# A change to a kernel

A Trainium2 kernel in raw Bass. Each change is traced through the code before it is run; then its result is given, and at the end why.

## The inputs

From the reference program:

~~~python
kernel_name = 'mk_adaln_attn_ffn_d1_seqx_r8_4bf9a1'
~~~

The reference program's inputs, by name, type and shape:

~~~text
x: float32 [4, 256, 256]
fside_BxSxS_0: float32 [4, 256, 256]
cond_512: float32 [4, 64]
L0_cond_w: float32 [256]
L0_cond_u: float32 [256]
L0_attn_Wq: float32 [2048, 256]
L0_attn_Wk: float32 [512, 256]
L0_attn_Wv: float32 [512, 256]
L0_attn_Wo: float32 [256, 2048]
L0_attn_q_scale: float32 [128]
L0_attn_k_scale: float32 [128]
L0_cond2_w: float32 [256]
L0_cond2_u: float32 [256]
L0_ffn_gate_w: float32 [64, 256]
L0_ffn_mask_up_w: float32 [8, 256, 8]
L0_ffn_gate_proj_w: float32 [8, 176, 256]
L0_ffn_up_proj_w: float32 [8, 176, 256]
L0_ffn_down_proj_w: float32 [8, 256, 176]
L0_ffn_inv_map: int32 [8, 8]
~~~

## The kernel

This version passes the check below. Parts that the changes do not touch are left out, as marked.

~~~python
import math
from contextlib import ExitStack
import concourse.bass as bass
from concourse import mybir
ALU = mybir.AluOpType
ACT = mybir.ActivationFunctionType
F32 = mybir.dt.float32
F32R = mybir.dt.float32r
I32 = mybir.dt.int32
X = mybir.AxisListType.X
B, T, C = 4, 256, 256
NH, NKV, D = 16, 4, 128
REP = NH // NKV
G, GS, FI = 8, 8, 176
E = G * GS
TOPK = 8
P = 128
CH = C // P
NPAIR, PT_ = 2, 512
TPP = PT_ // P
FT = G * FI // P
EPS = 1e-6
NEG_BIG = -1.0e30
BIG = 3.0e38
NSTAGE, NSLOT, NPS, NBC = 3, 6, 4, 3
KCAP = 30.0
SECOND = 5 * P
HALF_COLS = 6 * P
def table_col(g):
    return g * FI - SECOND * (g // 4)
EXP_CAP = math.exp(KCAP)
ORDERS = {
# ... lines 33 to 43 left out
FFN_ORDERS = {
# ... lines 45 to 49 left out
def first_tile(p, g):
    return 16 * p + 8 * (g // 2) + 2 * (g % 2)
def last_tile(p, g):
    return first_tile(p, g) + 5
def wkv(layer, b):
    return [("wkv", layer, b, k) for k in range(9 if layer == 1 else 7)]
def kv_k(p, half):
    t0 = 2 * half
    return [("K1", p, t0), ("K1", p, t0 + 1), ("K2", p, half), ("K3", p, t0), ("K3", p, t0 + 1)]
START = {
# ... lines 60 to 69 left out
RELEVANT = {
# ... lines 71 to 78 left out
def concerns(engine, st):
    parts = RELEVANT[engine].get(st[0], ())
    return parts is None or st[-1] in parts
NI = 16 * NPAIR
END = NI + 7
def make_plan(engine, order, ffn_order):
# ... lines 85 to 87 left out
    def put(where, i, st):
        if st not in START[engine] and concerns(engine, st):
            where[i].append(st)
# ... lines 91 to 94 left out
    calls = {(1, 1): [0, 0, 0, 0, 0, 0, 0, 0, 0], (1, 2): [3, 4, 4, 4, 4, 6, 6, 7, 7], (1, 3): [7, 8, 8, 8, 10, 11, 12, 12, 12],
             (2, 0): [12, 13, 13, 14, 14, 15, 16], (2, 1): [18, 19, 19, 19, 20, 21, 21],
             (2, 2): [21, 21, 22, 22, 23, 24, 24], (2, 3): [25, 26, 26, 26, 26, 28, 28]}
    for call, places in calls.items():
        for i, st in zip(places, wkv(*call)):
            put(bg, i, st)
    for k, i in enumerate([27, 29]):
        put(bg, i, ("gate", 0, k))
    for k, i in enumerate([30, 30, 31, 32, 34, 35, 36, 36, 37]):
        put(bg, i, ("route", 0, k))
    for n, back in enumerate([-2, -2, -2, -1, -3, -2, -2, -3]):
        put(bg, max(first_tile(*divmod(n, NKV)) + back, 0), ("split", "Q", n))
    for n, on in enumerate([5, 5, 5, 5, 3, 5, 5, 4]):
        put(bg, first_tile(*divmod(n, NKV)) + on, ("split", "O", n))
    early = [31, 35, 37]
    for f, i in enumerate(early):
        if i < END:
            put(bg, i, ("split", "F", f))
    for half, places in (((0, 1), [2, 4, 4, 5, 5]), ((1, 0), [15, 15, 15, 16, 17]), ((1, 1), [17, 18, 18, 19, 19])):
        for i, st in zip(places, kv_k(*half)):
            put(kv, i, st)
    for p, places in ((0, [3, 5, 6, 6]), (1, [21, 21, 23, 24])):
        for t, i in enumerate(places):
            put(kv, i, ("V", p, t))
    ahead = []
    for f, places in enumerate(([36, 37, 37], [45, 45, 45])):
        for kind, i in zip(("GA", "GB"), places):
            if i < END:
                put(bg, i, (kind, f))
                ahead.append((kind, f))
    for i in range(END):
        for kind, back in order:
            m = i - back
            if kind == "bg":
                if bg[i]:
                    plan.append(bg[i].pop(0))
            elif kind == "kv":
# ... lines 132 to 156 left out
    NF = FT * NPAIR
    plan += [("split", "F", f) for f, i in enumerate(early) if i >= END]
    per = {f: [] for f in range(NF)}
# ... lines 160 to 180 left out
PLANS = {engine: make_plan(engine, ORDERS[engine], FFN_ORDERS[engine]) for engine in ORDERS}
PLAN = PLANS["PE"]
BLOCKS = [s for s in PLAN if s[0] in ("small", "split") or s[0] == "R" and s[1] >= 6]
BLOCK_NO = {s: n for n, s in enumerate(BLOCKS)}
SPLITS = [s for s in BLOCKS if s[0] in ("split", "small")]
SPLIT_NO = {s: n for n, s in enumerate(SPLITS)}
BLOCK_COLS = {"R": 4 * FI, "small": 256, "K": 1024, "V": 1024, "Q": 1024, "O": 1024, "F": 768}
PROJ_SPLITS = [s for s in SPLITS if s[0] == "split" and s[1] in "KVQ"]
def last_projection(s):
    if s[1] == "Q":
        return PROJ[("A", last_tile(*divmod(s[2], NKV)))]
    return PROJ[("K1" if s[1] == "K" else "V", s[2], TPP - 1)]
def slot_of(s):
    if s[1] in "KVQ":
        return PROJ_SPLITS.index(s) % NPS
    if s[1] == "O":
        return NPS + s[2] % 2
    return s[2] % NSLOT
def numbered(kinds):
    return {s: n for n, s in enumerate([s for s in PLAN if s[0] in kinds])}
TOK = numbered(("K1", "A"))
PROJ = {s: n for n, s in enumerate([s for s in PLAN if s[0] in ("K1", "A", "V")
                                    or (s[0] == "route" and s[2] not in (2, 5))])}
PROJ_STEPS = list(PROJ)
WKV_CALLS = [(layer, b) for layer in (1, 2) for b in range(B)]
WKV_CALL = {call: n for n, call in enumerate(WKV_CALLS)}
TR_STEPS = [s for s in PLAN if s[0] in ("K3", "B", "D")]
TR = {s: n for n, s in enumerate(TR_STEPS)}
VNO = numbered(("V",))
RNO = numbered(("R",))
KNO = numbered(("K3",))
K_STEPS = list(KNO)
NORM = {st: n for n, st in enumerate([("K2", q[1], q[2] // 2) if q[0] == "K1" else ("N", q[1] // 2) for q in TOK
                                      if q[-1] % 2])}
ND = {1: 17, 2: 16}
NA = {1: 5, 2: 4}
def wkv_before(count, layer, b):
    return sum(count[call[0]] for call in WKV_CALLS[:WKV_CALL[(layer, b)]])
def last_call(layer, b):
    return wkv_before(ND, layer, b) + ND[layer]
def item(m):
    p, r = divmod(m, 16)
    high, r = divmod(r, 8)
    bb, r = divmod(r, 4)
    g, ti = 2 * high + r // 2, r % 2
    return p, g, 2 * bb + ti, bb, ti
def norm_slot(st):
    if st[0] == "K1":
        return NORM[("K2", st[1], st[2] // 2)], st[2] % 2
    return NORM[("N", st[1] // 2)], st[1] % 2
def units_before(m):
    return m + m // 2
def unit_heads(ti, j):
    return range(REP) if ti == 0 else range(2 * j, 2 * j + 2)
# ... lines 235 to 238 left out
def group_rows(m):
    first, last = P * m // FI, (P * m + P - 1) // FI
    return [(g, max(g * FI - P * m, 0), min((g + 1) * FI - P * m, P)) for g in range(first, last + 1)]
def spread_count(f):
    return sum(len(group_rows(k % FT)) for k in range(f % NBC, f + 1, NBC))
def program(nc, ins, out, group_scalars):
    ctx = ExitStack()
    with ctx:
        def sb(name, shape, dt=F32):
            return ctx.enter_context(nc.sbuf_tensor(name, shape, dt))
        def pb(name):
            return ctx.enter_context(nc.psum_tensor(name, [P, 512], F32))
        def sem(name):
            return ctx.enter_context(nc.semaphore(name))
# ... lines 253 to 263 left out
        half = sb("half", [P, B])
# ... lines 265 to 268 left out
        WH = sb("WH", [P, NSLOT, 1024], F32R)
        WL = sb("WL", [P, NSLOT, 1024], F32R)
        GWH = sb("GWH", [P, CH, 128], F32R)
        GWL = sb("GWL", [P, CH, 128], F32R)
        RH = sb("RH", [P, NPAIR, CH, PT_], F32R)
        RL = sb("RL", [P, NPAIR, CH, PT_], F32R)
        TE = T + 1
        E2, F2, B2 = (sb(n, [P, 2 * CH * TE]) for n in ("E2", "F2", "B2"))
        DEC = sb("DEC", [P, CH * TE])
        EU, EUX = (sb(n, [P, CH, T]) for n in ("EU", "EUX"))
        TH = sb("TH", [P, CH, PT_])
        def seg(x):
            return x.rearrange("p (s n) -> p s n", n=TE)[:, :, 0:T]
        EKV, EK = seg(E2[:, 0:CH * TE]), seg(E2[:, CH * TE:])
        NF, DF = seg(F2[:, 0:CH * TE]), seg(F2[:, CH * TE:])
        NB, DB = seg(B2[:, 0:CH * TE]), seg(B2[:, CH * TE:])
        kT = sb("kT", [P, NKV, PT_])
        V = sb("V", [P, TPP, NKV * D])
        QS = sb("QS", [P, 2, REP * D])
        QT = sb("QT", [P, 3, REP, P])
        SQ = sb("SQ", [P, 2, REP * D])
        NST = 4
        SS, VAR, LN, Y0, NA_, NB_, RQ = (sb(n, [P, NST, 2, REP]) for n in ("SS", "VAR", "LN", "Y0", "NA_", "NB_", "RQ"))
        MX, RS, RI = (sb(n, [P, 4, REP]) for n in ("MX", "RS", "RI"))
        PR = sb("PR", [P, 6, 512])
        PTS = sb("PTS", [P, 2, 2, REP, P])
        OH = sb("OH", [P, 1024], F32R)
        OL = sb("OL", [P, 1024], F32R)
        EX = sb("EX", [P, 2, 2, HALF_COLS], F32R)
        SX = sb("SX", [P, 2, B * T], F32R)
        SCR = sb("SCR", [G, B * T])
        SBC = sb("SBC", [P, NBC, PT_])
        bmask = V[:, :, :].rearrange("p t n -> p (t n)").rearrange("p (c g d e) -> p c g d e", c=CH, g=G, d=16)
        mup = sb("mup", [P, CH, E])
        def early_table(g):
            if g < 4:
                return PR[:, :, :].rearrange("p a n -> p (a n)")[:, 4 * FI * g:4 * FI * (g + 1)]
            return PTS[:, :, :, :, :].rearrange("p m s h n -> p (m s h n)")[:, 4 * FI * (g - 4):4 * FI * (g - 3)]
        LT = sb("LT", [E, PT_])
        RT = sb("RT", [P, 4, TPP, E])
        LG, SC, MR, FL = (RT[:, k, :, :] for k in range(4))
        QK = RT[:, :, :, :].rearrange("p k t e -> p (k t e)").rearrange("p (a n) -> p a n", a=2)
        def token_rows(st):
            return QK[:, KNO[("K3", st[1], st[2])] % 2, :] if st[0] == "K1" else QS[:, st[1] % 2, :]
        T8 = sb("T8", [P, TPP, 8])
        r4a, r4b, r4c = (sb(n, [P, TPP]) for n in ("r4a", "r4b", "r4c"))
        g8a, g8b = (sb(n, [P, TPP, G]) for n in ("g8a", "g8b"))
        ST = sb("ST", [P, TPP, 2, 4, 4, GS])
        SG8 = sb("SG8", [P, TPP, G])
        def gate1(b):
            if b < 2:
                return TH[:, :, b * T:(b + 1) * T]
            return ST[:, :, :, :, :, :].rearrange("p a h g d e -> p (a h g d e)").rearrange("p (b c n) -> p b c n", b=2, c=CH)[:, b - 2, :, :]
        OHs = OH[:, :].rearrange("p (h t) -> p h t", h=REP)
        OLs = OL[:, :].rearrange("p (h t) -> p h t", h=REP)
        acc = [pb("acc0"), pb("acc1")]
        proj = pb("proj")
        tr = [pb("tr0"), pb("tr1")]
        sc = [pb("sc0"), pb("sc1")]
        ov = pb("ov")
        names = """consts_in vecs_in cond_in side_in0 side_in1 side_in2 side_in3 x_in0 x_in1 x_in2 x_in3 table_in0 table_in1 table_in2 table_in3 table_in4 table_in5 mup_in imap_in stores_done
        pads_ready half_ready init_act init_dve zeros_ready key_scale_ready bmask_ready onehot_ready scalars_out
        split_hi split_lo ffn_used
        wkv_act wkv_dve tanh1_done r1_ready r2_ready tanh2_done base_gated rh2_done
        proj_full tr_full tok_ready square_ready sumsq_done var_ready rs_act rq_ready kn_ready q_turned k_turned v_ready table_full tables_cleared table_hi table_lo
        scores_full max_ready exp_done rinv_ready p_ready pt_act pt_dve ov_full o_hi o_lo wo_done x1_ready
        gate_full up_full first_rows tanh_done gate_used up_used a_ready a_hi a_lo y_full result_ready
        den_log rt_act rt_vec dve_link act_link pool_link""".split()
        s = {n: sem(n) for n in names}
        staged = [sem(f"staged{k}") for k in range(NSTAGE)]
        spread_in = [sem(f"spread_in{k}") for k in range(NBC)]
        block = ctx.enter_context(nc.Block())
        def cols(b):
            return slice(b * T, (b + 1) * T)
        def wait_split(eng, step):
            eng.wait_ge(s["split_lo"], SPLIT_NO[step] + 1)
        def wait_r(eng, b, layer):
            if layer == 1:
                eng.wait_ge(s["r1_ready"], b + 1)
            else:
                eng.wait_ge(s["r2_ready"], b // 2 + 1)
        def wait_proj_free(eng, step):
            n = PROJ[step]
# ... lines 352 to 354 left out
            if q[0] in ("K1", "A"):
                eng.wait_ge(s["square_ready"], TOK[q] + 1)
            elif q[0] == "V":
                eng.wait_ge(s["v_ready"], VNO[q] + 1)
            elif q[2] in (0, 3, 8):
                eng.wait_ge(s["rt_act"], RT_ACT[q[2]] + 7 * q[1])
            else:
                eng.wait_ge(s["rt_vec"], RT_VEC[q[2]] + 6 * q[1])
        RT_ACT = {0: 1, 2: 2, 3: 3, 5: 4, 6: 5, 7: 6, 8: 7}
        RT_VEC = {1: 1, 2: 2, 4: 3, 5: 4, 6: 5, 7: 6}
        def wait_turned(eng, t):
            q = TR_STEPS[t]
            if q[0] == "K3":
                eng.wait_ge(s["k_turned"], KNO[q] + 1)
            elif q[0] == "B":
                eng.wait_ge(s["q_turned"], q[1] + 1)
            elif q[2] == 0:
                eng.wait_ge(s["pt_act"], q[1] + 1)
            else:
                eng.wait_ge(s["pt_dve"], q[1] // 2 + 1)
        @block.sync
        def _(sp):
            def load(n):
                step = BLOCKS[n]
                if n >= NSTAGE:
                    old = BLOCKS[n - NSTAGE]
                    if old[0] == "R":
                        sp.wait_ge(s["table_full"], RNO[old] + 1)
                    else:
                        sp.wait_ge(s["split_lo"], SPLIT_NO[old] + 1)
# ... lines 385 to 395 left out
            def side(b):
                sp.dma_start(fT[:, :, cols(b)], ins["fT"][:, :, cols(b)]).then_inc(s[f"side_in{b}"], 16)
            def main(b):
                sp.dma_start(xT[:, :, cols(b)], ins["xT"][:, :, cols(b)]).then_inc(s[f"x_in{b}"], 16)
            def table(g):
                sp.dma_start(early_table(g), ins["tables"][g]).then_inc(s[f"table_in{g}"], 16)
# ... lines 402 to 423 left out
            def spread_scalars(f):
                p, m = divmod(f, FT)
                if m == 0:
                    tok = slice(p * PT_, (p + 1) * PT_)
                    sp.wait_ge(s["rt_act"], 7 * p + 7)
                    sp.dma_start(group_scalars[:, tok], SCR[:, tok]).then_inc(s["scalars_out"], 16)
                    sp.wait_ge(s["scalars_out"], 16 * (p + 1))
                if f >= NBC:
                    sp.wait_ge(s["a_ready"], f - NBC + 1)
                for g, lo, hi in group_rows(m):
                    sp.dma_start(SBC[lo:hi, f % NBC, :], group_scalars[g, p * PT_:(p + 1) * PT_].partition_broadcast(hi - lo)).then_inc(spread_in[f % NBC], 16)
# ... lines 435 to 440 left out
            for p in range(NPAIR):
                tok = slice(p * PT_, (p + 1) * PT_)
                for mc in range(2):
                    sp.wait_ge(s["result_ready"], 2 * p + mc + 1)
                    sp.dma_start(out[:, mc, tok], xT[:, mc, tok]).then_inc(s["stores_done"], 16)
            sp.wait_ge(s["stores_done"], 2 * 16 * NPAIR)
        @block.gpsimd
        def _(pool):
            link = [0]
            def linked(i):
                link[0] += 1
                i.then_inc(s["pool_link"], 1)
                pool.wait_ge(s["pool_link"], link[0])
            linked(pool.memset(V[:], 0.0))
            for a in range(2):
                i = pool.memset(EX[:, 1, a, :].bitcast(F32), 0.0)
            i.then_inc(s["tables_cleared"], 1)
            pool.wait_ge(s["mup_in"], 16)
            for g in range(G):
                i = pool.tensor_copy(bmask[:, :, g, 4 * (g % 4):4 * (g % 4) + 3, :],
                                     mup[:, :, GS * g:GS * g + GS].rearrange("p c (o e) -> p c o e", o=1).broadcast_to([P, CH, 3, GS]))
            i.then_inc(s["bmask_ready"], 1)
            for st in PLANS["POOL"]:
                if st == ("split", "K", 0):
                    continue
                if st[0] == "small" or st[0] == "split":
                    n, blk = SPLIT_NO[st], BLOCK_NO[st]
                    if n == 1:
                        pool.wait_ge(s["split_lo"], 1)
                    src = stage[:, blk % NSTAGE, :]
                    pool.wait_ge(staged[blk % NSTAGE], 16 * (blk // NSTAGE + 1))
                    pool.wait_ge(s["split_hi"], n + 1)
                    if st[0] == "small":
                        w = CH * P
                        hi, lo = (x[:, :, :].rearrange("p c n -> p (c n)") for x in (GWH, GWL))
                    else:
                        w = BLOCK_COLS[st[1]]
                        hi, lo = WH[:, slot_of(st), 0:w], WL[:, slot_of(st), 0:w]
                    for c in range(0, w, 256):
                        i = pool.tensor_tensor(lo[:, c:c + 256], src[:, c:c + 256], hi[:, c:c + 256].bitcast(F32), ALU.subtract)
                    i.then_inc(s["split_lo"], 1)
                elif st[0] == "zeros":
                    pool.wait_ge(s["wkv_dve"], last_call(1, B - 1))
                    pool.memset(ST[:], 0.0).then_inc(s["zeros_ready"], 1)
                elif st[0] == "S":
                    m = st[1]
                    p, g, t, bb, ti = item(m)
                    for j in range(ti + 1):
# ... lines 489 to 491 left out
                        pr = PR[:, u % 6, :].rearrange("p (h n) -> p h n", h=nh)
                        pool.wait_ge(s["rinv_ready"], u + 1)
                        pool.tensor_tensor(pr, pr, RI[:, m % 4, hs[0]:hs[0] + nh].rearrange("p (h o) -> p h o", o=1).broadcast_to([P, nh, 512 // nh]),
                                           ALU.mult).then_inc(s["p_ready"], 1)
                elif st[0] == "GL":
                    f = st[1]
                    sl = slice(512 * (f % 2), 512 * (f % 2) + 512)
                    pool.wait_ge(s["a_hi"], f + 1)
                    pool.tensor_tensor(OL[:, sl], PR[:, 4 + f % 2, :], OH[:, sl].bitcast(F32),
                                       ALU.subtract).then_inc(s["a_lo"], 1)
        @block.scalar
        def _(act):
            def exp(o, i, **k):
                return nc.scalar.activation(o, i, ACT.Exp, **k)
# ... lines 506 to 508 left out
            act.wait_ge(s["init_dve"], 1)
            exp(tf[:, B:2 * B], tf[:, 0:B], scale=-1.0).then_inc(s["init_act"], 1)
            act.wait_ge(s["vecs_in"], 16)
            exp(edec[:], vecs[:, 0:8]).then_inc(s["init_act"], 1)
            act.wait_ge(s["init_act"], 2)
            exp(edec[:, :], edec[:, :], scale=-1.0).then_inc(s["init_act"], 1)
            for st in PLANS["ACT"]:
                if st[0] in ("small", "split"):
# ... lines 517 to 536 left out
                    if old:
                        act.wait_ge(s["proj_full"], last_projection(old) + 1)
                    nc.scalar.copy(WH[:, slot, 0:w], src[:, 0:w]).then_inc(s["split_hi"], 1)
                elif st[0] == "tanh":
                    b = st[1]
                    act.wait_ge(s[f"x_in{b}"], 16)
                    nc.scalar.activation(gate1(b), xT[:, :, cols(b)], ACT.Tanh, scale=0.5).then_inc(s["tanh1_done"], 1)
                elif st[0] == "logs":
                    nc.scalar.preload_act_table_set("natural_log_exp_and_others")
                elif st[0] == "wkv":
# ... lines 547 to 562 left out
                    if k == 6:
                        act.wait_ge(s["wkv_dve"], wkv_before(ND, L, b) + 11)
                        nc.scalar.activation(EK, DF, ACT.Ln).then_inc(s["den_log"], 1)
                        act.wait_ge(s["den_log"], w + 1)
                        exp(EK, EK, scale=-1.0).then_inc(s["wkv_act"], 1)
                    if k == 7:
                        act.wait_ge(s["wkv_dve"], last_call(L, b))
                        nc.scalar.copy(RH[:, b // 2, :, cols(b % 2)], NF).then_inc(s["wkv_act"], 1)
                elif st[0] == "gate":
                    p = st[1]
                    if st[2] == 0:
                        act.wait_ge(s["x1_ready"], 2 * (p + 1))
                        if p:
                            act.wait_ge(s["r2_ready"], p)
                        nc.scalar.activation(TH[:], xT[:, :, p * PT_:(p + 1) * PT_], ACT.Tanh, scale=0.5).then_inc(s["tanh2_done"], 1)
                        if p == 0:
                            nc.scalar.preload_act_table_set("natural_log_exp_and_others")
                    else:
                        act.wait_ge(s["base_gated"], p + 1)
                        last = max(PROJ[q] for q in PROJ if q[0] == "V" and q[1] == p)
                        last = max(last, PROJ[("A", 16 * p + 15)])
                        act.wait_ge(s["proj_full"], last + 1)
                        nc.scalar.copy(RH[:, p, :, :], TH[:]).then_inc(s["rh2_done"], 1)
                elif st[0] in ("K1", "A"):
                    e = TOK[st]
                    act.wait_ge(s["proj_full"], PROJ[st] + 1)
                    if st[0] == "A" and st[1] >= 2:
                        act.wait_ge(s["tr_full"], TR[("B", st[1] - 2)] + 1)
                    if st[0] == "K1" and KNO[("K3", st[1], st[2])] >= 2:
                        act.wait_ge(s["tr_full"], TR[K_STEPS[KNO[("K3", st[1], st[2])] - 2]] + 1)
                    nc.scalar.copy(token_rows(st), proj[:]).then_inc(s["tok_ready"], 1)
                    if e >= 2:
                        act.wait_ge(s["sumsq_done"], e - 1)
                    nc.scalar.activation(SQ[:, e % 2, :], proj[:], ACT.Square).then_inc(s["square_ready"], 1)
                elif st[0] in ("N", "K2"):
                    n = NORM[st]
                    act.wait_ge(s["var_ready"], n + 1)
                    nc.scalar.activation(LN[:, n % NST, :, :], VAR[:, n % NST, :, :], ACT.Ln).then_inc(s["act_link"], 1)
                    act.wait_ge(s["act_link"], n + 1)
                    exp(Y0[:, n % NST, :, :], LN[:, n % NST, :, :], scale=-0.5).then_inc(s["rs_act"], 1)
                elif st[0] == "K3":
                    t = TR[st]
                    act.wait_ge(s["tr_full"], t + 1)
                    act.wait_ge(s["key_scale_ready"], 1)
                    if st[1] == 1:
                        act.wait_ge(s["scores_full"], units_before(11 + (4 if st[2] >= 2 else 0)) + 2)
                    nc.scalar.activation(kT[:, :, P * st[2]:P * st[2] + P], tr[t % 2][:].rearrange("p (g n) -> p g n", g=NKV),
                                         ACT.Copy, scale=qks[:, 0:1]).then_inc(s["k_turned"], 1)
                elif st[0] == "V":
                    act.wait_ge(s["proj_full"], PROJ[st] + 1)
                    if VNO[st] == 0:
                        act.wait_ge(s["table_full"], G)
                    if st[1] == 1:
                        act.wait_ge(s["ov_full"], 12 + (4 if st[2] >= 2 else 0))
                    nc.scalar.copy(V[:, st[2], :], proj[:]).then_inc(s["v_ready"], 1)
                elif st[0] == "table":
                    h = st[1]
                    act.wait_ge(s["table_full"], 4 * h + 4)
                    act.wait_ge(s["tables_cleared"], 2)
                    for g in range(4 * h, 4 * h + 4):
                        rows = slice(32 * (g % 4), 32 * (g % 4) + 32)
                        i = nc.scalar.copy(EX[rows, h, :, table_col(g):table_col(g) + FI], acc[h][rows, 0:2 * FI].rearrange("p (a n) -> p a n", a=2))
                    i.then_inc(s["table_hi"], 1)
                elif st[0] == "B":
                    m, t = st[1], TR[st]
                    act.wait_ge(s["tr_full"], t + 1)
                    if m >= 3:
                        act.wait_ge(s["scores_full"], units_before(m - 2))
                    nc.scalar.copy(QT[:, m % 3, :, :], tr[t % 2][:].rearrange("p (h n) -> p h n", h=REP)).then_inc(s["q_turned"], 1)
                elif st[0] == "X":
                    m = st[1]
# ... lines 634 to 643 left out
                elif st[0] == "D" and st[2] == 0:
                    m, t = st[1], TR[st]
                    ti = item(m)[4]
                    act.wait_ge(s["tr_full"], t + 1)
                    if m == 0:
                        act.wait_ge(s["table_full"], 6)
                    if m >= 2:
                        act.wait_ge(s["ov_full"], m - 1)
# ... lines 652 to 657 left out
                elif st[0] == "E":
# ... lines 659 to 661 left out
                    if m >= 2:
                        act.wait_ge(s["wo_done"], m // 2)
                    nc.scalar.copy(OHs[:, :, P * ti:P * ti + P], ov[:].rearrange("p (h n) -> p h n", h=REP)).then_inc(s["o_hi"], 1)
                elif st[0] == "route":
                    _, p, k = st
                    tok = slice(p * PT_, (p + 1) * PT_)
                    if k in (0, 3, 6, 7, 8):
                        act.wait_ge(s["proj_full"], PROJ[st] + 1)
                    if k in (0, 3):
                        if k == 0 and p:
                            act.wait_ge(s["proj_full"], PROJ[("route", 0, 8)] + 1)
                        nc.scalar.copy(LT[:], proj[0:E, :]).then_inc(s["rt_act"], 1)
                    if k == 2:
                        act.wait_ge(s["rt_vec"], 6 * p + RT_VEC[1])
# ... lines 676 to 679 left out
                    if k in (6, 7):
                        nc.scalar.copy(SX[:, k - 6, tok], proj[:]).then_inc(s["rt_act"], 1)
                    if k == 8:
                        nc.scalar.copy(SCR[:, tok], proj[0:G, :]).then_inc(s["rt_act"], 1)
                elif st[0] == "GT":
                    f = st[1]
# ... lines 686 to 688 left out
                    else:
                        act.wait_ge(s["tr_full"], len(TR_STEPS))
                    nc.scalar.activation(PR[:, f % 2, :], sc[f % 2][:], ACT.Tanh, scale=0.5).then_inc(s["tanh_done"], 1)
                elif st[0] == "GH":
                    f = st[1]
# ... lines 694 to 700 left out
        def _(dve):
            v = nc.vector
            link = [0]
            def linked(i):
                link[0] += 1
                i.then_inc(s["dve_link"], 1)
                dve.wait_ge(s["dve_link"], link[0])
            v.memset(E2[:], 0.0).then_inc(s["pads_ready"], 1)
            v.memset(DEC[:], 0.0).then_inc(s["pads_ready"], 1)
            for a in range(2):
                i = v.memset(EX[:, 0, a, :].bitcast(F32), 0.0)
            i.then_inc(s["tables_cleared"], 1)
            dve.wait_ge(s["cond_in"], 16)
            v.tensor_reduce(tf[:, 0:B], cond[:], X, ALU.add).then_inc(s["init_dve"], 1)
            dve.wait_ge(s["pads_ready"], 2)
            dve.wait_ge(s["side_in0"], 16)
# ... lines 717 to 719 left out
            linked(v.reciprocal(tf[:, 3 * B:4 * B], tf[:, 2 * B:3 * B]))
            v.tensor_scalar(half[:], tf[:, 3 * B:4 * B], 0.5, 0.5, ALU.mult, ALU.add).then_inc(s["half_ready"], 1)
            def late_factors():
                linked(v.tensor_scalar(half_mix[:], tf[:, 3 * B:4 * B], -0.1, -0.4, ALU.mult, ALU.add))
                dve.wait_ge(s["vecs_in"], 16)
                v.tensor_scalar(qks[:], vecs[:, 8:9], vecs[:, 9:10], -float(D) ** -0.5, ALU.mult, ALU.mult).then_inc(s["key_scale_ready"], 1)
            def wkv(L, b, k):
                f = fT[:, :, cols(b)]
# ... lines 728 to 730 left out
                def done(i):
                    i.then_inc(s["wkv_dve"], 1)
                def after(n):
                    dve.wait_ge(s["wkv_dve"], n0 + n)
                def scan(out, d, x):
                    done(v.tensor_tensor_scan(out, d, x, 0.0, ALU.mult, ALU.add))
# ... lines 737 to 774 left out
                        after(13)
                        done(v.scalar_tensor_tensor(out=NF, in0=gate1(b), scalar=1.0, in1=NF, op0=ALU.add, op1=ALU.mult))
                        n = 15
                    dve.wait_ge(s["wkv_act"], a0 + 4)
                    done(v.tensor_tensor(EKV, DF, EK, ALU.mult))
                    after(n)
                    done(v.scalar_tensor_tensor(out=DF, in0=EKV, scalar=2.0, in1=EK, op0=ALU.subtract, op1=ALU.mult))
                    after(n + 1)
                    o = NF if L == 1 else f
                    done(v.scalar_tensor_tensor(out=o, in0=NF, scalar=half_mix[:, b:b + 1], in1=DF, op0=ALU.mult, op1=ALU.mult))
                elif k == 8:
                    dve.wait_ge(s["wkv_act"], a0 + 5)
                    hi = RH[:, b // 2, :, cols(b % 2)]
                    v.tensor_tensor(RL[:, b // 2, :, cols(b % 2)], NF, hi.bitcast(F32), ALU.subtract).then_inc(s["r1_ready"], 1)
            def sum_squares(st):
                e = TOK[st]
                n, half_ = norm_slot(st)
                dve.wait_ge(s["square_ready"], e + 1)
                v.tensor_reduce(SS[:, n % NST, half_, :], SQ[:, e % 2, :].rearrange("p (h n) -> p h n", h=REP), X,
                                ALU.add).then_inc(s["sumsq_done"], 1)
                if half_:
                    dve.wait_ge(s["sumsq_done"], e + 1)
                    v.tensor_scalar(VAR[:, n % NST, :, :], SS[:, n % NST, :, :], 1.0 / D, EPS, ALU.mult, ALU.add).then_inc(s["var_ready"], 1)
            def refine(st):
                n = NORM[st]
                dve.wait_ge(s["rs_act"], n + 1)
                y, a, b_, r, var = (x[:, n % NST, :, :] for x in (Y0, NA_, NB_, RQ, VAR))
                linked(v.scalar_tensor_tensor(out=a, in0=y, scalar=0.5, in1=var, op0=ALU.mult, op1=ALU.mult))
                linked(v.tensor_tensor(b_, a, y, ALU.mult))
                v.scalar_tensor_tensor(out=r, in0=b_, scalar=1.5, in1=y, op0=ALU.subtract, op1=ALU.mult).then_inc(s["rq_ready"], 1)
            def route(p, k):
                tok = slice(p * PT_, (p + 1) * PT_)
                def last(i):
                    i.then_inc(s["rt_vec"], 1)
                def spread(x, n):
                    return x.rearrange("p a (b o) -> p a b o", o=1).broadcast_to([P, TPP, G, n])
                def spread3(x):
                    return x.rearrange("p (a o) -> p a o", o=1).broadcast_to([P, TPP, E])
                pj = proj[:, 0:TPP * E].rearrange("p (a n) -> p a n", a=TPP)
                if k == 1:
                    if p == 0:
                        dve.wait_ge(s["tr_full"], TR[K_STEPS[-1]] + 1)
                    dve.wait_ge(s["proj_full"], PROJ[("route", p, 1)] + 1)
                    linked(v.tensor_reduce(r4a[:], pj, X, ALU.max))
                    last(v.tensor_tensor(LG, pj, spread3(r4a[:]), ALU.subtract))
                elif k == 2:
                    dve.wait_ge(s["rt_act"], 7 * p + 2)
                    linked(v.tensor_reduce(r4b[:], LG, X, ALU.add))
                    linked(v.reciprocal(r4c[:], r4b[:]))
                    linked(v.tensor_tensor(SC, LG, spread3(r4c[:]), ALU.mult))
                    for t in range(TPP):
                        v.max(T8[:, t, :], SC[:, t, :]).then_inc(s["dve_link"], 1)
                    link[0] += TPP
                    dve.wait_ge(s["dve_link"], link[0])
                    for t in range(TPP):
                        v.match_replace(MR[:, t, :], T8[:, t, :], SC[:, t, :], 0.0).then_inc(s["dve_link"], 1)
                    link[0] += TPP
                    dve.wait_ge(s["dve_link"], link[0])
                    last(v.tensor_tensor(SC, SC, MR, ALU.subtract))
                elif k == 4:
                    dve.wait_ge(s["proj_full"], PROJ[("route", p, 4)] + 1)
                    linked(v.tensor_copy(FL, pj))
                    linked(v.tensor_reduce(SG8[:], FL.rearrange("p a (g j) -> p a g j", g=G), X, ALU.add))
                    dve.wait_ge(s["zeros_ready"], 1)
                    linked(v.tensor_scalar(MR, FL, 0.0, -1e9, ALU.is_equal, ALU.mult))
                    linked(v.tensor_tensor(MR, MR, FL, ALU.add))
                    m4 = MR.rearrange("p a (g j) -> p a g j", g=G)
                    linked(v.tensor_reduce(g8b[:], m4, X, ALU.max))
                    last(v.tensor_tensor(m4, m4, spread(g8b[:], GS), ALU.subtract))
                elif k == 5:
                    dve.wait_ge(s["rt_act"], 7 * p + 4)
                    m4 = MR.rearrange("p a (g j) -> p a g j", g=G)
                    linked(v.tensor_reduce(g8a[:], m4, X, ALU.add))
                    linked(v.reciprocal(g8b[:], g8a[:]))
                    linked(v.tensor_tensor(FL.rearrange("p a (g j) -> p a g j", g=G), m4, spread(g8b[:], GS), ALU.mult))
                    fl = FL.rearrange("p a (g j) -> p a g j", g=G)
                    s0, s1, s2 = (ST[:, :, :, :, copy, :].rearrange("p a h g j -> p a (h g) j") for copy in range(3))
                    linked(v.tensor_copy(s0, fl))
                    linked(v.tensor_copy(s1, fl))
                    last(v.tensor_copy(s2, fl))
                elif k in (6, 7):
                    dve.wait_ge(s["rt_act"], 7 * p + k - 1)
                    sx = SX[:, k - 6, tok]
                    last(v.scalar_tensor_tensor(out=sx, in0=sx.bitcast(F32), scalar=soft_rest, in1=proj[:], op0=ALU.mult, op1=ALU.add))
            for st in PLANS["DVE"]:
# ... lines 860 to 865 left out
                elif st[0] == "gate":
                    p = st[1]
                    if st[2] == 0:
                        dve.wait_ge(s["tanh2_done"], p + 1)
                        dve.wait_ge(s["wkv_dve"], last_call(2, 2 * p + 1))
                        v.scalar_tensor_tensor(out=TH[:], in0=TH[:], scalar=1.0, in1=fT[:, :, p * PT_:(p + 1) * PT_], op0=ALU.add,
                                               op1=ALU.mult).then_inc(s["base_gated"], 1)
                    else:
                        dve.wait_ge(s["rh2_done"], p + 1)
# ... lines 875 to 877 left out
                elif st[0] == "K2":
                    n = NORM[st]
                    refine(st)
                    dve.wait_ge(s["rq_ready"], n + 1)
                    for half_ in range(2):
                        qs = token_rows(("K1", st[1], 2 * st[2] + half_)).rearrange("p (h n) -> p h n", h=REP)
                        v.tensor_tensor(qs, qs, RQ[:, n % NST, half_, :].rearrange("p (h o) -> p h o", o=1).broadcast_to([P, REP, D]),
                                        ALU.mult).then_inc(s["kn_ready"], 1)
                elif st[0] == "N":
                    refine(st)
                elif st[0] == "table":
                    h = st[1]
                    dve.wait_ge(s["table_hi"], h + 1)
                    dve.wait_ge(s["consts_in"], 16)
                    for g in range(4 * h, 4 * h + 4):
                        rows = slice(32 * (g % 4), 32 * (g % 4) + 32)
                        ex = EX[rows, h, :, table_col(g):table_col(g) + FI]
                        i = v.scalar_tensor_tensor(out=ex, in0=ex.bitcast(F32), scalar=table_rest[rows, :],
                                                   in1=acc[h][rows, 0:2 * FI].rearrange("p (a n) -> p a n", a=2), op0=ALU.mult, op1=ALU.add)
                    i.then_inc(s["table_lo"], 1)
                elif st[0] == "onehot":
                    dve.wait_ge(s["imap_in"], 16)
# ... lines 900 to 902 left out
                elif st[0] == "C":
                    m = st[1]
                    p, g, t, bb, ti = item(m)
                    n, half_ = norm_slot(("A", m))
                    dve.wait_ge(s["rq_ready"], n + 1)
                    for j in range(ti + 1):
                        u = units_before(m) + j
# ... lines 910 to 912 left out
                        if u == 0:
                            dve.wait_ge(s["table_full"], 4)
                        if u >= 6:
                            q = unit_tr[u - 6]
                            dve.wait_ge(s["tr_full"], q + 1)
                        for k, h in enumerate(hs):
                            i = v.tensor_tensor_reduce(PR[:, u % 6, w * k:w * k + w], sc[u % 2][:, w * k:w * k + w], mask[:, 256 - w:256],
# ... lines 920 to 929 left out
                elif st[0] == "D" and st[2] == 1:
                    m, t = st[1], TR[st]
                    dve.wait_ge(s["tr_full"], t + 1)
                    if m >= 2:
                        dve.wait_ge(s["ov_full"], m - 1)
# ... lines 935 to 942 left out
                elif st[0] == "x1":
                    p = st[1]
                    dve.wait_ge(s["wo_done"], 8 * (p + 1))
                    for mc in range(2):
                        o = xT[:, mc, p * PT_:(p + 1) * PT_]
                        v.tensor_tensor(o, o, acc[mc][:], ALU.add).then_inc(s["x1_ready"], 1)
                elif st[0] == "route":
                    route(st[1], st[2])
                elif st[0] == "GU":
# ... lines 952 to 955 left out
                    v.scalar_tensor_tensor(out=PR[:, 2 + f % 2, :], in0=PR[:, f % 2, :], scalar=1.0, in1=sc[f % 2][:],
                                           op0=ALU.add, op1=ALU.mult).then_inc(s["gate_used"], 1)
                    dve.wait_ge(s["up_full"], f + 1)
                    dve.wait_ge(s["gate_used"], f + 1)
                    v.tensor_tensor(PR[:, 2 + f % 2, :], PR[:, 2 + f % 2, :], tr[f % 2][:], ALU.mult).then_inc(s["up_used"], 1)
                    dve.wait_ge(spread_in[f % NBC], 16 * spread_count(f))
                    dve.wait_ge(s["up_used"], f + 1)
# ... lines 963 to 975 left out
        def _(pe):
            mm, tp = nc.tensor.matmul, nc.tensor.transpose
            def three(o, lh, ll, rh, rl, first, last):
                mm(o, lh, rh, start=first, stop=False, skip_group_check=True)
                mm(o, lh, rl, start=False, stop=False, skip_group_check=True)
                return mm(o, ll, rh, start=False, stop=last, skip_group_check=True)
            def wblock(st, lo, hi):
                return WH[:, slot_of(st), lo:hi], WL[:, slot_of(st), lo:hi]
            def project(st, p, t, wst):
# ... lines 985 to 993 left out
                for ch in range(CH):
                    i = mm(proj[:], rh[ch], wl[ch], start=False, stop=ch == CH - 1, skip_group_check=True)
                i.then_inc(s["proj_full"], 1)
            def turn(st, blocks):
                t = TR[st]
                if t >= 2:
                    wait_turned(pe, t - 2)
                for k, x in enumerate(blocks):
                    i = tp(tr[t % 2][:, P * k:P * k + P], x, ident)
                i.then_inc(s["tr_full"], 1)
            pe.wait_ge(s["consts_in"], 16)
            for st in PLAN:
                if st[0] == "R":
# ... lines 1007 to 1017 left out
                    for a in range(2):
                        for ch in range(CH):
                            i = mm(acc[g // 4][:, a * FI:(a + 1) * FI], bmask[:, ch, g, :, :].rearrange("p d e -> p (d e)"), wts[:, a, ch, :],
                                   start=(g % 4 == 0 and a == 0 and ch == 0), stop=(g % 4 == 3 and a == 1 and ch == CH - 1), skip_group_check=True)
                    i.then_inc(s["table_full"], 1)
                elif st[0] == "K1":
                    project(st, st[1], st[2], ("split", "K", st[1]))
# ... lines 1025 to 1029 left out
                elif st[0] == "K3":
                    rows = token_rows(("K1", st[1], st[2]))
                    pe.wait_ge(s["kn_ready"], KNO[st] + 1)
                    turn(st, [rows[:, D * h:D * h + D] for h in range(NKV)])
                elif st[0] == "B":
                    rows = token_rows(("A", st[1]))
                    pe.wait_ge(s["tok_ready"], TOK[("A", st[1])] + 1)
                    turn(st, [rows[:, D * h:D * h + D] for h in range(REP)])
                elif st[0] == "C":
                    m = st[1]
                    p, g, t, bb, ti = item(m)
                    pe.wait_ge(s["q_turned"], m + 1)
                    pe.wait_ge(s["k_turned"], 4 * p + t + 1)
                    for j in range(ti + 1):
                        u = units_before(m) + j
# ... lines 1045 to 1061 left out
                elif st[0] == "E":
# ... lines 1063 to 1065 left out
                    if ti:
                        pe.wait_ge(s["pt_dve"], m // 2 + 1)
                    pe.wait_ge(s["v_ready"], 4 * p + t + 1)
                    if m:
                        pe.wait_ge(s["o_lo"], m)
# ... lines 1071 to 1074 left out
                elif st[0] == "F":
# ... lines 1076 to 1080 left out
                    if n == 0:
                        pe.wait_ge(s["table_lo"], 2)
                    if n == 8:
                        pe.wait_ge(s["x1_ready"], 2)
# ... lines 1085 to 1090 left out
                elif st[0] == "route":
# ... lines 1092 to 1117 left out
                    elif k == 8:
                        for t in range(TPP):
                            i = tp(proj[0:G, P * t:P * t + P], SG8[:, t, :], ident)
                    i.then_inc(s["proj_full"], 1)
                elif st[0] in ("GA", "GB"):
                    f = st[1]
# ... lines 1124 to 1133 left out
                        if f >= 2:
                            pe.wait_ge(s["gate_used"], f - 1)
                        else:
                            pe.wait_ge(s["max_ready"], 48)
                    else:
                        a, bank = 1, tr[f % 2]
                        if f >= 2:
                            pe.wait_ge(s["up_used"], f - 1)
                        else:
                            wait_turned(pe, len(TR_STEPS) - 1)
                            wait_turned(pe, len(TR_STEPS) - 2)
                    for ch in range(CH):
                        w = wblock(wst, 256 * a + P * ch, 256 * a + P * ch + P)
                        three(bank[:], w[0], w[1], RH[:, p, ch, :], RL[:, p, ch, :], ch == 0, False)
                    pe.wait_ge(s["rt_vec"], 6 * p + 6)
                    if f == 0:
                        pe.wait_ge(s["table_lo"], 2)
                    for h, c0 in halves:
                        i = mm(bank[:], EX[:, h, a, c0:c0 + P], SX[:, h, tok], start=False, stop=(h, c0) == halves[-1], skip_group_check=True)
                    i.then_inc(s["gate_full" if a == 0 else "up_full"], 1)
                elif st[0] == "Y":
                    f = st[1]
                    p, m = divmod(f, FT)
                    wst = ("split", "F", f)
                    pe.wait_ge(s["a_lo"], f + 1)
                    if f == 0:
                        pe.wait_ge(s["x1_ready"], 4)
                    if f == FT:
                        pe.wait_ge(s["result_ready"], 2)
                    sl = slice(512 * (f % 2), 512 * (f % 2) + 512)
                    for mc in range(2):
                        w = wblock(wst, 512 + P * mc, 512 + P * mc + P)
                        i = three(acc[mc][:], w[0], w[1], OH[:, sl], OL[:, sl], m == 0, m == FT - 1)
                        if mc == 0 and m == FT - 1:
                            i.then_inc(s["first_rows"], 1)
                    i.then_inc(s["ffn_used"], 1)
def kernel(**inputs):
# ... lines 1171 to 1173 left out
    def chunked(w):
        return np.ascontiguousarray(w.T.reshape(CH, P, -1).transpose(1, 0, 2))
# ... lines 1176 to 1198 left out
    both = np.stack([gp, up], axis=1)
    a["tables"] = np.ascontiguousarray(both.reshape(P, 2, CH, G, FI).transpose(3, 0, 1, 2, 4)).reshape(G, P, 4 * FI)
    down = i["L0_ffn_down_proj_w"].transpose(0, 2, 1).reshape(FT, P, C)
    tiles = both.reshape(P, 2, CH, FT, P).transpose(3, 0, 1, 2, 4).reshape(FT, P, 512)
# ... lines 1203 to 1205 left out
    for name, x in a.items():
        arrays[f"in_{name}"] = x
        ins[name] = nc.dram_tensor(f"in_{name}", x.shape, mybir.dt.from_np(x.dtype), kind="ExternalInput").ap()
    out = nc.dram_tensor("out_0", (P, CH, B * T), F32, kind="ExternalOutput").ap()
    scalars = nc.dram_tensor("group_scalars", (G, B * T), F32, kind="Internal").ap()
# ... lines 1211 to 1215 left out
~~~

## The check

Each version is built for the chip and then run in the instruction-level simulator with its race detector on. The run must end, and the outputs must be finite and agree with the reference within bounds. A version can fail by a data race, a semaphore race, a deadlock, NaN or inf, wrong values, a read of memory that it has not written, or a refusal by the build. The simulator fills memory that was never written with NaN and refuses most reads of bytes that still belong to an earlier tile.

## Change 1, to the kernel above

~~~diff
--- before.py
+++ after.py
@@ -1149,6 +1149,9 @@
                     if f == 0:
                         pe.wait_ge(s["table_lo"], 2)
                     for h, c0 in halves:
+                        if f == 4:
+                            mm(bank[:], EX[64:128, h, a, c0:c0 + P], SX[64:128, h, tok], start=False, stop=False, skip_group_check=True)
+                            mm(bank[:], EX[0:64, h, a, c0:c0 + P], SX[0:64, h, tok], start=False, stop=False, skip_group_check=True)
                         i = mm(bank[:], EX[:, h, a, c0:c0 + P], SX[:, h, tok], start=False, stop=(h, c0) == halves[-1], skip_group_check=True)
                     i.then_inc(s["gate_full" if a == 0 else "up_full"], 1)
                 elif st[0] == "Y":
~~~

### Trace

1. The diff has one hunk, in the PE loop, in the `("GA", "GB")` branch. Inside `for h, c0 in halves:`, for `f == 4`, two `mm` are added before the existing one. Both write `bank[:]` (128 partitions x 512 fp32, a whole 2 KiB bank). They read rows 64:128, then rows 0:64, of `EX[.., h, a, c0:c0 + P]` and `SX[.., h, tok]`, with `start=False, stop=False` and no semaphore increment.

2. Trips. At f = 3 and f = 5 the condition is false and nothing changes. FT = 8*176/128 = 11, so f = 4 gives p = 0, m = 4, and the second pair's tile with m = 4 is f = 15, which is untouched. The branch serves both kinds, so at f = 4 it runs for GA with a = 0 and for GB with a = 1. The assignment of `halves` is left out. Tile 4 covers rows 512 to 639, in groups 2 and 3 (`group_rows(4)`: 352 to 527 and 528 to 703). Both groups have g // 4 = 0, so `table_col` puts them in half 0 at columns 512 to 639, inside HALF_COLS = 768.

3. Are the operands legal? The stationary slice is [64, 128] and the moving slice is [64, 512], both F32R in SBUF, starting at the same partition (64, then 0). 512 fp32 outputs fill one bank. Row starts at 0 and 64 are allowed tile positions, and the output starts at partition 0. Nothing here invites a refusal.

4. Are the bytes written and ordered? `EX` is cleared by DVE and Pool, filled by `table_hi`, then finished by `table_lo`. Each half's `table_lo` wait sits at `f == 0` as `>= 2`, earlier on the same PE stream. `SX` for p = 0 is finished by route steps 6 and 7; `pe.wait_ge(s["rt_vec"], 6 * p + 6)` is 6 here and precedes the loop. Both kinds meet it before the added reads, so input data is safe.

5. Is the bank free of its old reader? GB at f = 4 uses `tr[0]` after `up_used >= 3`, the consumer of f = 2. GA has `gate_used >= 3`; its bank line is left out, but the DVE reader at f = 4 uses `sc[f % 2]`, that is `sc[0]`. The readers of f = 4 wait on `gate_full` and `up_full`, still incremented by the last `mm`. Counts stay one per tile. No wait is starved, and no engine other than PE touches the bank during the group.

6. Do the PE writes order among themselves? The last `three` matmul has K = 128 and occupies all row groups, so the K = 64 at rows 64:128 shares rows with it. The next added `mm` uses rows 0:64, disjoint from rows 64:128. The Trainium skill's tensor engine page says matmuls on different row tiles run concurrently in the array, started about 4 ns apart, while completing in program order. That completion order does not separate their streams of 512 columns: both write the same 128 partitions of the same bank at once.

7. Does something make this harmless? The Trainium skill's PSUM page states that different row tiles cannot access one bank at the same time, that software must synchronize them, and that such a pair in one bank and quadrant raises `PSUM_COLLISION` at 4 or more fp32 columns. Here there are 512 columns in all four quadrants, in one tiling mode (64 rows each). No wait, increment or full-K matmul stands between the two added lines. The third `mm`, K = 128, overlaps both sets of rows, but it comes after the pair and cannot part them. This is an unordered pair of writes to one bank.

8. What about the sums? `start=False` accumulates, since the bits were set by `three` with `ch == 0` as first. The two halves together equal one full product `EX.T @ SX`, and the existing `mm` adds it again. Gate and up rows of tile 4 for the first 512 tokens thus hold the routed term twice. The result stays finite, and the values would be off for 128 of 1408 hidden rows. Whether that exceeds the bounds depends on magnitudes not printed.

9. Weighing. Builder legality, data readiness and semaphore counts hold. Two faults remain: the row-tile pair on one bank, met at GA of f = 4 on every schedule because the two instructions are adjacent, and the doubled term, visible only when outputs are compared. The bank conflict is met first. The forecast is a data race on PSUM, with wrong values as the alternative should the detector not model row tiles.

Verdict before the run: it fails with a data race (chance of passing: 4 in 100).

### Result

The version failed with a data race.

~~~text
PsumBankConflict: PSUM bank conflict (core 0): PE WRITE(sc0) and the earlier PE WRITE(sc0) both use PSUM bank 5, partitions 0-31, and nothing orders them: the earlier instruction is PE instruction #1347 and engine PE is only synchronized with PE instructions through #1316. PSUM collision: two Tensor Engine matmuls from different row tiles (stationary operands at SBUF partitions 64 and 0, tiling mode 64x128) write the same PSUM bank quadrant (partitions 0-127 and 0-127) without ordering. The PE array runs different row tiles of one tiling mode concurrently; on trn2 this is NRT error 1004 (PSUM_COLLISION) at 4 or more fp32 columns per matmul and silently wrong sums at 1-2 columns.
Prior Instruction I-5209 :  PE Matmult wait:S[rt_vec]>=6 out=[dt.float32@sc0_set:[[512, 128], [1, 512]]] in=[dt.float32r@SX_set+131072:[[2048, 64], [1, 512]], dt.float32r@EX_set+197120:[[3072, 64], [1, 128]]] start_tensor_calc=False stop_tensor_calc=False tile_size=(64, 128) tile_position=(64, 0) 
Current Instruction I-5210 :  PE Matmult out=[dt.float32@sc0_set:[[512, 128], [1, 512]]] in=[dt.float32r@SX_set:[[2048, 64], [1, 512]], dt.float32r@EX_set+512:[[3072, 64], [1, 128]]] start_tensor_calc=False stop_tensor_calc=False tile_size=(64, 128) tile_position=(0, 0) 
~~~

## Trying a fix

Steps 6 and 7 found it: I-5209 (rows 64:128) and I-5210 (rows 0:64) write sc0, bank 5, with PE synchronized only through #1316, before #1347. A repair must wait between them on a completion count, and drop step 8's duplicate product at `f == 4`.

~~~diff
--- before.py
+++ after.py
@@ -334,5 +334,5 @@
         scores_full max_ready exp_done rinv_ready p_ready pt_act pt_dve ov_full o_hi o_lo wo_done x1_ready
         gate_full up_full first_rows tanh_done gate_used up_used a_ready a_hi a_lo y_full result_ready
-        den_log rt_act rt_vec dve_link act_link pool_link""".split()
+        den_log rt_act rt_vec dve_link act_link pool_link pe_link""".split()
         s = {n: sem(n) for n in names}
         staged = [sem(f"staged{k}") for k in range(NSTAGE)]
@@ -976,4 +976,9 @@
         def _(pe):
             mm, tp = nc.tensor.matmul, nc.tensor.transpose
+            link = [0]
+            def linked(i):
+                link[0] += 1
+                i.then_inc(s["pe_link"], 1)
+                pe.wait_ge(s["pe_link"], link[0])
             def three(o, lh, ll, rh, rl, first, last):
                 mm(o, lh, rh, start=first, stop=False, skip_group_check=True)
@@ -1151,7 +1156,8 @@
                     for h, c0 in halves:
                         if f == 4:
-                            mm(bank[:], EX[64:128, h, a, c0:c0 + P], SX[64:128, h, tok], start=False, stop=False, skip_group_check=True)
-                            mm(bank[:], EX[0:64, h, a, c0:c0 + P], SX[0:64, h, tok], start=False, stop=False, skip_group_check=True)
-                        i = mm(bank[:], EX[:, h, a, c0:c0 + P], SX[:, h, tok], start=False, stop=(h, c0) == halves[-1], skip_group_check=True)
+                            linked(mm(bank[:], EX[64:128, h, a, c0:c0 + P], SX[64:128, h, tok], start=False, stop=False, skip_group_check=True))
+                            i = mm(bank[:], EX[0:64, h, a, c0:c0 + P], SX[0:64, h, tok], start=False, stop=(h, c0) == halves[-1], skip_group_check=True)
+                        else:
+                            i = mm(bank[:], EX[:, h, a, c0:c0 + P], SX[:, h, tok], start=False, stop=(h, c0) == halves[-1], skip_group_check=True)
                     i.then_inc(s["gate_full" if a == 0 else "up_full"], 1)
                 elif st[0] == "Y":
~~~

The wait on `pe_link` holds the rows 0:64 matmul until the rows 64:128 matmul has completed, for GA and GB alike, with the count following program order. The two halves now stand in for the full product, so the routed term is added once. The last matmul still raises `gate_full` or `up_full`. One semaphore is added. The remaining risk is `halves` holding two entries at `f == 4`, which step 2's columns make unlikely. Chance of passing: 91 in 100.

The patched version passed the check.

The run confirms that the wait on `pe_link`, with the full product moved under `else`, passes; no chip ran the patched version. It cures the fault at GA and GB of f = 4. It gives up the overlap of the two row tiles and the repeated product. The added wait and the removal of the repeated product were not tested apart, so the pass does not prove that the doubled term broke the bounds. The wait is not the only possible repair, as the try has it: the single full product alone, as before the change, would also leave no such pair. The try rests on `halves`, left out, holding one entry there.

## Why change 1 failed

The Trainium skill's PSUM page decides it: two TensorE matmuls from different row tiles of one tiling mode must not write one bank and quadrant together, and software has to order them. Before the change, each product in this loop had K = 128 and filled all row groups, so no two row tiles met in `bank[:]` and PE queue order was enough. A chip would be harmed: the page reports error 1004 at 4 or more fp32 columns per matmul, and here there are 512.

The trace in hindsight. The forecast was right. Steps 6 and 7 decided it. Step 5 left the GA bank partly open because its line is left out, and the message settles it as `sc0`. Step 2 placed tile 4 at columns 512 to 639 of half 0 while `halves` was left out, and the printed EX offset agrees. The doubled term of step 8 follows from the code, but the failing run stopped before any output was compared, so its size against the bounds is not known. The patched version does not have it. The like pair in GB of f = 4, on `tr[0]`, was not reached in the failing run; in the patched version the same wait orders it.

To carry over. PE program order is not enough for such a pair of one tiling mode. Check also whether the original full product still stands and counts the term twice.
